# A change to a kernel

A Trainium2 kernel in raw Bass. Each change is traced through the code before it is run; then its result is given, and at the end why.

## The inputs

The reference program's inputs, by name, type and shape:

~~~text
L0_attn_x: float32 [4, 1024, 256]
L0_attn_l_q1: float32 [8]
L0_attn_l_k1: float32 [8]
L0_attn_l_q2: float32 [8]
L0_attn_l_k2: float32 [8]
L0_attn_wq: float32 [512, 256]
L0_attn_wk: float32 [512, 256]
L0_attn_wv: float32 [256, 256]
L0_attn_wo: float32 [256, 256]
L0_ffn_router_weight: float32 [8, 256]
L0_ffn_router_bias: float32 [8]
L0_ffn_gate_up_proj: float32 [8, 256, 512]
L0_ffn_gate_up_proj_bias: float32 [8, 512]
L0_ffn_down_proj: float32 [8, 256, 256]
L0_ffn_down_proj_bias: float32 [8, 256]
~~~

## The kernel

This version passes the check below. Parts that the changes do not touch are left out, as marked.

~~~python
import math
from contextlib import ExitStack
import concourse.bass as bass
from concourse import mybir
F32 = mybir.dt.float32
F32R = mybir.dt.float32r
BF16 = mybir.dt.bfloat16
U32 = mybir.dt.uint32
I32 = mybir.dt.int32
ALU = mybir.AluOpType
ACT = mybir.ActivationFunctionType
AX = mybir.AxisListType
B, S, D = 4, 1024, 256
NH, DH = 8, 32
T = B * S
E, I, LIMIT, ALPHA = 8, 256, 7.0, 1.702
# ... lines 17 to 22 stand in the diff
CT = CH // P
NCH = T // CH
QT = S // P
MASKED = -1.0e30
QKT = 2 * 2 * NH * DH // P
NIT = B * NH // 2
NQ = 2 * QT
TOP_K = 2
SLOT_TILES = T * TOP_K // P + E
KB_UNIT = 4
def credited(it, per, event):
    return (it + 1) * per + event + 1
NP = QT
# ... lines 36 to 39 left out
def long_q(p):
    return QT - 1 - p % (NP // 2)
# ... lines 42 to 75 left out
def absent(it, p):
    return isinstance(it, int) and (it == 0 and p < 0 or it == NIT - 1 and p >= NP)
def build(nc, x, wqk, wv, wo, lam, rw, rb, gu, gub, dn, dnb, out):
    with ExitStack() as ctx:
        def sb(name, shape, dt=F32, where=ctx):
            return where.enter_context(nc.sbuf_tensor(name, shape, dt))
        def sem(name):
            return ctx.enter_context(nc.semaphore(name))
        q_parts = nc.dram_tensor("q_parts", (NIT, 2, P, S), F32, kind="Internal").ap()
        k_parts = nc.dram_tensor("k_parts", (NIT, 2, P, S), F32, kind="Internal").ap()
        xn_dram = nc.dram_tensor("xn_dram", (T, D), F32, kind="Internal").ap()
        ids_dram = nc.dram_tensor("ids_dram", (SLOT_TILES * P, ID_WORDS), I32, kind="Internal").ap()
        y_dram = nc.dram_tensor("y_dram", (Y_ROWS, D), F32, kind="Internal").ap()
# ... lines 89 to 94 left out
        sum_strips = sb("sum_strips", [P, 2, 2, DH])
        VO = sb("VO", [P, NIT, QT, 2 * DH])
        d1_all = sb("d1_all", [P, B * NH, QT])
        lam_in = sb("lam_in", [P, 4, NH])
        lam_w = sb("lam_w", [P, 2, NH])
        lam_s = sb("lam_s", [P, 8])
        neg_lam = lam_s[:, 6:7]
        wo_sb = sb("wo_sb", [P, HC, D])
        weight = sb("weight", [P, T // P, TOP_K])
# ... lines 104 to 107 left out
        xs_first = sb("xs_first", [P, D])
# ... lines 109 to 117 left out
        before = routing(E * E).rearrange("p (e f) -> p e f", e=E)
# ... lines 119 to 130 left out
        def load_head(sp, it, u, Q, K):
            rows = slice(u * 2 * DH, (u + 1) * 2 * DH)
            for g in range(4):
                qp = q_parts[it, g % 2, rows, :].rearrange("(m d) t -> d m t", m=2)
                kp = k_parts[it, g // 2, rows, :].rearrange("(m d) t -> d m t", m=2)
                sp.dma_start(Q[g * DH:(g + 1) * DH, :, :].bitcast(F32), qp).then_inc(qk_loaded[u], 16)
                sp.dma_start(K[g * DH:(g + 1) * DH, :, :].bitcast(F32), kp).then_inc(qk_loaded[u], 16)
# ... lines 138 to 142 left out
        with ExitStack() as ph:
            wqk_sb = sb("wqk_sb", [P, HC, QKT * P], where=ph)
            wv_sb = sb("wv_sb", [P, HC, D + E], where=ph)
# ... lines 146 to 151 left out
            cmp = sb("cmp", [P, QT * E * E], where=ph)
            ranks = sb("ranks", [P, 3, QT, E], where=ph)
# ... lines 154 to 157 left out
            X = [sb(f"X{h}", [P, CT, D], where=ph) for h in range(2)]
            XN = [sb(f"XN{h}", [P, CT, D], where=ph) for h in range(2)]
# ... lines 160 to 203 left out
            with nc.Block(no_gpsimd_drain=True) as block:
                @block.gpsimd
                def _(pool):
# ... lines 207 to 241 left out
                    nc.gpsimd.tensor_scalar(count_128, count_f[:, 0:T // P], float(P), None, ALU.mult
                                            ).then_inc(consts_done, 1)
                @block.sync
                def _(sp):
# ... lines 246 to 249 left out
                    sp.dma_start(wv_sb[:, :, 0:D], wv.rearrange("(c p) n -> p c n", p=P)).then_inc(w_loaded, 16)
                    sp.dma_start(wv_sb[:, :, D:], rw.rearrange("(c p) n -> p c n", p=P)).then_inc(w_loaded, 16)
# ... lines 252 to 254 left out
                    xn_v = xn_dram.rearrange("(c t p) d -> c p t d", c=NCH, p=P)
# ... lines 256 to 267 left out
                    with sp.Fori(0, B - 1) as b:
# ... lines 269 to 283 left out
                def _(dve):
# ... lines 285 to 290 left out
                    def variance(b, h):
# ... lines 292 to 302 left out
                        nc.vector.tensor_scalar(ve[:], mv[:, :, 1], LN_EPS, None, ALU.add).then_inc(var_ready, 1)
                    def inverse_deviation(b, h):
# ... lines 305 to 307 left out
                        nc.vector.reciprocal(rs[:], sd[:]).then_inc(ln_step, 1)
                        dve.wait_ge(ln_step, credited(b, 2 * LN_OPS, base + 8))
                        nc.vector.tensor_tensor(nt[:], rs[:], rs[:], ALU.mult).then_inc(ln_step, 1)
                        dve.wait_ge(ln_step, credited(b, 2 * LN_OPS, base + 9))
                        nc.vector.tensor_tensor(nt[:], nt[:], ve[:], ALU.mult).then_inc(ln_step, 1)
                        dve.wait_ge(ln_step, credited(b, 2 * LN_OPS, base + 10))
                        nc.vector.tensor_scalar(nt[:], nt[:], -0.5, 1.5, ALU.mult, ALU.add).then_inc(ln_step, 1)
                        dve.wait_ge(ln_step, credited(b, 2 * LN_OPS, base + 11))
                        nc.vector.tensor_tensor(rs[:], rs[:], nt[:], ALU.mult).then_inc(ln_step, 1)
                    def normalise(b, h):
                        b, h = b + h // 2, h % 2
                        dve.wait_ge(ln_step, credited(b, 2 * LN_OPS, h * LN_OPS + 12))
                        dve.wait_ge(xn_stored[h], 16 * (b + 1))
                        dve.wait_ge(xnT_bank, credited(b, 4, 2 * h + 1 - 4))
                        for i in range(CT):
                            last = nc.vector.tensor_scalar(XN[h][:, i, :], X[h][:, i, :], mv[:, i, 0:1],
                                                           rs[:, i:i + 1], ALU.subtract, ALU.mult)
                        last.then_inc(xn_ready, 1)
# ... lines 326 to 332 left out
                    def rank(b):
# ... lines 334 to 338 left out
                        tiles = bass.ds(b * QT, QT)
                        dve.wait_ge(logits_ready, credited(b, 8, 7))
                        own = logits[:, tiles, :].unsqueeze(3).broadcast_to([P, QT, E, E])
                        other = logits[:, tiles, :].unsqueeze(2).broadcast_to([P, QT, E, E])
                        c4 = cmp[:, 0:QT * E * E].rearrange("p (t e f) -> p t e f", e=E, f=E)
                        c3 = cmp[:, 0:QT * E * E].rearrange("p (t k) -> p t k", t=QT)
                        then(nc.vector.tensor_tensor(c4, other, own, ALU.is_equal))
                        then(nc.vector.tensor_tensor(c3, c3, before.rearrange("p e f -> p (e f)").unsqueeze(1)
                                                     .broadcast_to([P, QT, E * E]), ALU.mult))
                        then(nc.vector.tensor_reduce(ranks[:, 0], c4, AX.X, ALU.add))
                        then(nc.vector.tensor_tensor(c4, other, own, ALU.is_gt))
                        then(nc.vector.tensor_reduce(ranks[:, 1], c4, AX.X, ALU.add))
                        then(nc.vector.tensor_tensor(ranks[:, 2], ranks[:, 0], ranks[:, 1], ALU.add))
# ... lines 352 to 354 left out
                        nc.vector.tensor_tensor(chosen_b[:, tiles, :], chosen[:, 0, tiles, :],
                                                chosen[:, 1, tiles, :], ALU.add).then_inc(chosen_ready, 1)
                        ck = cmp[:, 0:TOP_K * QT * E].rearrange("p (k t e) -> p k t e", k=TOP_K, e=E)
                        for k in range(TOP_K):
                            then(nc.vector.tensor_tensor(ck[:, k], chosen[:, k, tiles, :], logits[:, tiles, :],
                                                         ALU.mult))
                        then(nc.vector.tensor_reduce(top[:, 0:2, tiles], ck, AX.X, ALU.add))
                    def low_parts(b, h, tiles, then_normalise=False):
                        for i in tiles:
                            dve.wait_ge(hi_ready, credited(b, 2 * QKT, h * QKT + i))
                            scale = 1.0 / math.sqrt(DH) if i < QKT // 2 else 1.0
                            nc.vector.scalar_tensor_tensor(
                                out=PARTS[i][:, 1, :], in0=qkbank[i % 4], scalar=scale,
                                in1=PARTS[i][:, 0, :].bitcast(F32), op0=ALU.mult, op1=ALU.subtract
                            ).then_inc(lo_ready, 1)
                            if then_normalise and i in NORMALISE_AFTER:
                                (variance, inverse_deviation, normalise)[NORMALISE_AFTER.index(i)](b, h + 1)
                    def add_bias(b, h, tiles=range(CT)):
                        for i in tiles:
                            dve.wait_ge(v_ready, credited(b, 8, 4 * h + i))
                            nc.vector.tensor_tensor(logits[:, bass.ds(b * QT + h * CT + i, 1), :],
                                                    vbank[i % 2][:, D:D + E].unsqueeze(1),
                                                    rb_sb[:].unsqueeze(1), ALU.add).then_inc(logits_ready, 1)
                    variance(0, 0)
                    inverse_deviation(0, 0)
                    normalise(0, 0)
# ... lines 381 to 390 left out
                    nc.vector.tensor_tensor(lam_w[:], lam_in[:, 0:4:2, :], lam_in[:, 1:4:2, :], ALU.mult
                                            ).then_inc(lam_step, 1)
                    dve.wait_ge(lam_step, 1)
                    nc.vector.tensor_reduce(lam_s[:, 0:2], lam_w[:], AX.X, ALU.add).then_inc(lam_step, 1)
                    with dve.Fori(0, B - 1) as b:
# ... lines 396 to 417 left out
                    tokens, tiles, first, end, first_slot = (per_e[:, i] for i in range(5))
                    then(nc.vector.tensor_reduce(tokens, bank7[:, 0:NT * E].rearrange("p (t e) -> p e t", e=E), AX.X,
                                                 ALU.add))
                    low_parts(B - 1, 1, range(QKT // 2, QKT // 2 + 2))
                    ce = rcmp[:, 0:E * NT].rearrange("p (e t) -> p e t", e=E)
                    then(nc.vector.tensor_tensor(ce, tokens.unsqueeze(2).broadcast_to([P, E, NT]),
                                                 count_128.unsqueeze(1).broadcast_to([P, E, NT]), ALU.is_gt))
                    then(nc.vector.tensor_reduce(tiles, ce, AX.X, ALU.add))
                    cf = rcmp[:, 0:E * E].rearrange("p (e f) -> p e f", e=E)
                    then(nc.vector.tensor_tensor(cf, before, tiles.unsqueeze(1).broadcast_to([P, E, E]), ALU.mult))
                    then(nc.vector.tensor_reduce(first, cf, AX.X, ALU.add))
                    then(nc.vector.tensor_tensor(end, first, tiles, ALU.add))
                    nc.vector.tensor_scalar(first_slot, first, float(P), None, ALU.mult)
                    low_parts(B - 1, 1, range(QKT // 2 + 2, QKT))
                    cs = rcmp[:, 0:SLOT_TILES * E].rearrange("p (s e) -> p s e", e=E)
                    then(nc.vector.tensor_tensor(cs, end.unsqueeze(1).broadcast_to([P, SLOT_TILES, E]),
                                                 count_f.unsqueeze(2).broadcast_to([P, SLOT_TILES, E]), ALU.is_le))
                    then(nc.vector.tensor_reduce(rcmp[:, SLOT_TILES * E:], cs, AX.X, ALU.add))
# ... lines 436 to 441 left out
                    then(nc.vector.tensor_scalar(top[:, 3], top[:, 4], 1.0, None, ALU.add))
                    then(nc.vector.reciprocal(weight[:, :, 0], top[:, 3]))
                    then(nc.vector.tensor_tensor(weight[:, :, 1], weight[:, :, 0], top[:, 4], ALU.mult))
# ... lines 445 to 448 left out
                    nc.vector.tensor_scalar(neg_lam, lam_s[:, 4:5], -L_INIT, None, ALU.add
                                            ).then_inc(lam_step, 1)
                @block.scalar
                def _(act):
# ... lines 453 to 457 left out
                    def deviation(b, h):
                        b, h = b + h // 2, h % 2
                        act.wait_ge(var_ready, credited(b, 2, h))
                        nc.scalar.activation(sd[:], ve[:], ACT.Sqrt).then_inc(std_ready, 1)
# ... lines 462 to 473 left out
                    def high_parts(b, h, tiles, more=False):
                        for i in tiles:
                            act.wait_ge(qk_bank, credited(b, 2 * QKT, h * QKT + i))
                            act.wait_ge(parts_stored[i], 16 * (2 * b + h + 1))
                            scale = 1.0 / math.sqrt(DH) if i < QKT // 2 else 1.0
                            nc.scalar.mul(PARTS[i][:, 0, :], qkbank[i % 4], scale).then_inc(hi_ready, 1)
                            if i == NORMALISE_AFTER[1] and more:
                                deviation(b, h + 1)
                    def values_out(b, h, tiles=range(CT)):
                        for i in tiles:
                            act.wait_ge(v_bank, credited(b, 8, 4 * h + i))
                            nc.scalar.copy(VO[:, bass.ds(b * (NH // 2), NH // 2), h * CT + i, :],
                                           vbank[i % 2][:, 0:D].rearrange("p (j d) -> p j d", d=2 * DH)
                                           ).then_inc(v_ready, 1)
                    def chunk(b, h):
                        high_parts(b, h, range(QKT), more=True)
# ... lines 490 to 498 left out
                    with act.Fori(0, B - 1) as b:
# ... lines 500 to 509 left out
                def _(pe):
# ... lines 511 to 538 left out
                    def values(b, h, tiles=range(CT)):
                        pe.wait_ge(xnT_ready, credited(b, 4, 2 * h + 1))
                        for i in tiles:
                            pe.wait_ge(logits_ready, credited(b, 8, 4 * h + i - 2))
                            for c in range(HC):
                                last = nc.tensor.matmul(vbank[i % 2][:, 0:D + E],
# ... lines 545 to 554 left out
                    with pe.Fori(0, B - 1) as b:
# ... lines 556 to 567 left out
        dn_sb = sb("dn_sb", [P, HC, E, D])
        dnb_sb = sb("dnb_sb", [P, E, D])
        with ExitStack() as ph:
            Qs = [Qs_first, sb("Qs_second", [P, 2, S], F32R, where=ph)]
            Ks = [Ks_first, sb("Ks_second", [P, 2, S], F32R, where=ph)]
            Vj = [sb(f"Vj{u}", [P, QT, DH], where=ph) for u in range(2)]
# ... lines 574 to 576 left out
            Ob = [sb(f"Ob{i}", [P, P + 2 * DH], where=ph) for i in range(2)]
            dsum = [sb(f"dsum{u}", [P, QT, 2], where=ph) for u in range(2)]
            nmax = sb("nmax", [P, 2 * NQ], where=ph)
            sort_slot = sb("sort_slot", [P, NP // 2, TOP_K], U32, where=ph)
            sort_id = xs_first[:, D - NP * ID_WORDS:].bitcast(I32).rearrange(
# ... lines 582 to 585 left out
            d1_kept = sem("d1_kept")
# ... lines 587 to 598 left out
            short_exped = sem("short_exped")
# ... lines 600 to 622 left out
            def run_pairs(eng, ahead, frame):
                for p in range(-ahead, NP):
                    frame(0, p)
                with eng.Fori(1, NIT - 1) as it:
                    for p in range(NP):
                        frame(it, p)
                for p in range(NP):
                    frame(NIT - 1, p)
            with nc.Block(no_gpsimd_drain=True) as block:
                @block.sync
                def _(sp):
# ... lines 634 to 640 left out
                    def load_expert(e):
                        one = bass.ds(e, 1)
# ... lines 643 to 647 left out
                    with sp.Fori(0, FREE_EXPERTS) as it:
# ... lines 649 to 652 left out
                    with sp.Fori(FREE_EXPERTS, E) as it:
# ... lines 654 to 656 left out
                    with sp.Fori(E, SORT_ITS + 2) as it:
# ... lines 658 to 663 left out
                    with sp.Fori(SORT_ITS + 2, NIT - 1) as it:
# ... lines 665 to 667 left out
                def _(pool):
                    pool.sem_inc(vj_ready, 2)
                    pool.sem_inc(d1_kept, 2)
                    def copy_v(it, u):
                        pool.wait_ge(pv_done, credited(it, NP, NP // 2 * (u + 1) - 1 - NP))
                        nc.gpsimd.tensor_copy(Vj[u][:].unsqueeze(1), VO[:, bass.ds(it, 1), :, u * DH:(u + 1) * DH]
                                              ).then_inc(vj_ready, 1)
                    def keep_rows(it, p):
# ... lines 676 to 682 left out
                        nc.gpsimd.tensor_copy(
                            VO[:, bass.ds(of, 1), lo:hi + 1:hi - lo, h * DH:(h + 1) * DH],
# ... lines 685 to 695 left out
                    def double(src, span):
                        nc.gpsimd.tensor_copy(run[1 - src][:, 0:span, :], run[src][:, 0:span, :])
                        then(nc.gpsimd.tensor_tensor(run[1 - src][:, span:, :], run[src][:, span:, :],
                                                     run[src][:, 0:NT - span, :], ALU.add))
                    def slots_of_tokens():
                        then(nc.gpsimd.tensor_tensor(run[0][:], run[1][:], pre, ALU.add))
                        then(nc.gpsimd.tensor_tensor(run[1][:], run[0][:],
                                                     first_slot.unsqueeze(1).broadcast_to([P, NT, E]), ALU.add))
                    def slots_chosen():
                        for k in range(TOP_K):
                            then(nc.gpsimd.tensor_tensor(ck[:, k], chosen[:, k], run[1][:], ALU.mult))
                    def slots_kept():
                        cv = rcmp[:, 0:TOP_K * NT * E].rearrange("p (v e) -> p v e", e=E)
                        then(nc.gpsimd.tensor_tensor(cv[:, :, 0:4], cv[:, :, 0:4], cv[:, :, 4:8], ALU.add))
                        then(nc.gpsimd.tensor_tensor(cv[:, :, 0:2], cv[:, :, 0:2], cv[:, :, 2:4], ALU.add))
                        then(nc.gpsimd.tensor_tensor(cv[:, :, 0:1], cv[:, :, 0:1], cv[:, :, 1:2], ALU.add))
# ... lines 712 to 728 left out
                    def sort_ids(it, p):
                        if p == 0:
                            if not isinstance(it, int):
                                pool.wait_ge(ids_sorted, 16 * NP * (it - 1))
                            tiles = bass.ds((it - 1) * (NP // 2), NP // 2)
                            nc.gpsimd.tensor_copy(sort_slot[:], slot_of[:, tiles, :]).then_inc(row_slot_ready, 1)
                            nc.gpsimd.tensor_copy(sort_id, row_ids[:, tiles, :].unsqueeze(3).broadcast_to(
# ... lines 736 to 739 left out
                        for n in SORT_AT.get(p, ()):
                            i, k = n // TOP_K, n % TOP_K
                            pool.indirect_dma_start(ids_dram, bass.IndirectOffsetOnAxis(sort_slot[:, i, k:k + 1], 0),
                                                    sort_id[:, i, k, :], None).then_inc(ids_sorted, 16)
                    def tokens_of_slots():
                        pool.wait_ge(rows_known, 16)
                        for i, (row, token) in enumerate(((slot_rows, slot_tokens), (slot_tokens, slot_tokens))):
                            past = xs_first[:, 0:SLOT_TILES].bitcast(I32)
                            nc.gpsimd.tensor_scalar(past, row[:], T, T, ALU.is_ge, ALU.mult).then_inc(tokens_step, 1)
# ... lines 749 to 751 left out
                    def keep_d1(it, u):
# ... lines 753 to 755 left out
                        nc.gpsimd.tensor_copy(d1_all[:, bass.ds(it * 2 + u, 1), :],
                                              dsum[u][:, :, 0].unsqueeze(1)).then_inc(d1_kept, 1)
                    def iteration(it, after):
                        for p in range(NP):
# ... lines 760 to 765 left out
                            after(it, p)
# ... lines 767 to 769 left out
                    def first_rows(it, p):
                        if p == 1:
                            tokens_of_slots()
                            pool.indirect_dma_start(xs_first[:], None, xn_dram, bass.IndirectOffsetOnAxis(
# ... lines 774 to 777 left out
                    with pool.Fori(2, SORT_ITS + 1) as it:
                        iteration(it, sort_ids)
                    with pool.Fori(SORT_ITS + 1, NIT - 1) as it:
                        iteration(it, nothing)
                    iteration(NIT - 1, first_rows)
                    keep_rows(NIT - 1, NP)
# ... lines 784 to 824 left out
                def sum_rows(p):
                    return nc.tensor.matmul(ob[:, P:P + 2 * DH], Ob[p % 2][:, 0:P],
                                            sum_strips[:, layout(p), :, :].rearrange("p m d -> p (m d)"),
                                            start=True, stop=True, skip_group_check=True)
                def values(it, p):
# ... lines 830 to 839 left out
                    for first, final, g, k, i, kb in strips(p):
                        last = nc.tensor.matmul(
                            ob[DH * g:DH * (g + 1), 0:P], Vj[head][:, kb, :],
                            AT[unit(p, k) % 6][:, i * P:(i + 1) * P], start=first, stop=final,
                            tile_position=(0, DH * g), skip_group_check=True)
                    last.then_inc(pv_done, 1)
                @block.tensor
                def _(pe):
# ... lines 848 to 861 left out
                    pe.wait_ge(o_out, credited(NIT - 1, NP, NP - 1))
                    sum_rows(NP - 1).then_inc(pv_done, 1)
                def exp_long(it, p, m):
# ... lines 865 to 870 left out
                    if m == 0:
                        nc.scalar.wait_ge(turned, credited(it, UNITS, unit(p - LONG_PR, LONG1)))
                        if p % (NP // 2) == 0:
                            nc.scalar.wait_ge(d1_kept, credited(it, 2, head - 2))
                    nc.scalar.activation(long_probs(p)[:, m, 0:N], long_slot[m][:, 0:N], ACT.Exp,
                                         bias=nmax[:, 4 * p + m:4 * p + m + 1], scale=1.0,
                                         accum_out=dsum[head][:, q, m:m + 1]).then_inc(long_exped, 1)
                def exp_short(it, p, m):
# ... lines 879 to 886 left out
                    nc.scalar.activation(short_probs(p)[:, m, 0:N], short_at(p, m)[:, 0:N], ACT.Exp,
                                         bias=nmax[:, 4 * p + 2 + m:4 * p + 3 + m], scale=1.0,
# ... lines 889 to 898 left out
                def out_rows(it, p):
# ... lines 900 to 904 left out
                    nc.scalar.copy(Ob[p % 2][:], ob[:, 0:P + 2 * DH]).then_inc(o_out, 1)
                @block.scalar
                def _(act):
# ... lines 908 to 921 left out
                    act.wait_ge(pv_done, credited(NIT - 1, NP, NP))
                    act.wait_ge(o_kept, credited(NIT - 1, NP, NP - 2))
                    nc.scalar.copy(Ob[0][:, P:], ob[:, P:P + 2 * DH]).then_inc(o_out, 1)
# ... lines 925 to 948 left out
                def inverse(it, p):
# ... lines 950 to 954 left out
                    nc.vector.reciprocal(rec[:, 2 * p:2 * p + 2], both(dsum[head_of(p)][:, :, 1], p)
                                         ).then_inc(rec_done, 1)
                def ratio(it, p):
# ... lines 958 to 961 left out
                    nc.vector.scalar_tensor_tensor(out=coef[:, 2 * p:2 * p + 2],
                                                   in0=both(dsum[head_of(p)][:, :, 0], p), scalar=neg_lam,
                                                   in1=rec[:, 2 * p:2 * p + 2], op0=ALU.mult, op1=ALU.mult
                                                   ).then_inc(coef_done, 1)
                def combine_long(it, p):
# ... lines 967 to 972 left out
                    nc.vector.scalar_tensor_tensor(
                        out=probs[:, 0, 0:N], in0=probs[:, 1, 0:N], scalar=coef[:, 2 * p + 1:2 * p + 2],
                        in1=probs[:, 0, 0:N], op0=ALU.mult, op1=ALU.add).then_inc(long_combined, 1)
                def combine_short(it, p):
# ... lines 977 to 982 left out
                    nc.vector.scalar_tensor_tensor(
                        out=probs[:, 0, 0:N], in0=probs[:, 1, 0:N], scalar=coef[:, 2 * p:2 * p + 1],
                        in1=probs[:, 0, 0:N], op0=ALU.mult, op1=ALU.add).then_inc(short_combined, 1)
                @block.vector
                def _(dve):
# ... lines 988 to 990 left out
                    dve.sem_inc(coef_done, NP)
                    dve.sem_inc(long_combined, NP)
                    dve.sem_inc(short_combined, NP)
                    def frame(it, p):
                        max_short(it, p + 1, 1)
                        max_long(it, p + 2, 0)
                        inverse(it, p + 1)
                        combine_short(it, p)
                        ratio(it, p + 1)
                        max_short(it, p + 2, 0)
# ... lines 1001 to 1006 stand in the diff
            hid = [sb(f"hid{u}", [P, 2 * I], where=ph) for u in range(2)]
            gate_tanh = [sb(f"gate_tanh{u}", [P, I], where=ph) for u in range(2)]
            glu = [sb(f"glu{u}", [P, I], where=ph) for u in range(2)]
            up = [sb(f"up{u}", [P, I], where=ph) for u in range(2)]
            act_in = [sb(f"act_in{u}", [P, I], where=ph) for u in range(2)]
            act_T = [sb(f"act_T{u}", [P, HC, P], where=ph) for u in range(2)]
            ys = [sb(f"ys{u}", [P, D], where=ph) for u in range(2)]
            xs_turned = sem("xs_turned")
            xsT_ready = sem("xsT_ready")
            hid_bank = sem("hid_bank")
# ... lines 1017 to 1034 left out
            with nc.Block(no_gpsimd_drain=True) as block:
                @block.gpsimd
                def _(pool):
                    def rows_in(n):
                        pool.wait_ge(xs_turned, seen(n // 2 - 1, n % 2))
                        pool.indirect_dma_start(xs[n % 2][:], None, xn_dram, bass.IndirectOffsetOnAxis(
                            slot_tokens[:, n:n + 1], 0)).then_inc(xs_loaded[n % 2], 16)
                    def results_out(n):
                        pool.wait_ge(y_ready, seen(n // 2, n % 2))
                        pool.indirect_dma_start(y_dram, bass.IndirectOffsetOnAxis(slot_rows[:, n:n + 1], 0),
                                                ys[n % 2][:], None).then_inc(y_stored[n % 2], 16)
                    pool.indirect_dma_start(xs[1][:], None, xn_dram, bass.IndirectOffsetOnAxis(
                        slot_tokens[:, 1:2], 0)).then_inc(xs_loaded[1], 16)
                    for u in range(2):
# ... lines 1049 to 1058 stand in the diff
                    registers = [eng.alloc_register(f"expert{n}") for n in range(4)]
                    def load(i):
                        eng.load(registers, expert_rows[0:1, bass.ds(i, 1), :].rearrange("p o n -> p (o n)"))
                        return [bass.RuntimeValue.of_register_unchecked(r, min_val=0, max_val=E - 1)
                                for r in registers]
                    return load
                def there(it, n):
                    return not isinstance(it, int) or 0 <= 2 * it + n < SLOT_TILES
                def run_steps(eng, step, load=None):
                    load = load or (lambda it: None)
                    step(0, 0, load(0))
                    with eng.Fori(0, NIT3 - 2) as it:
# ... lines 1071 to 1086 left out
                def gate_and_up(it, n, experts_of):
# ... lines 1088 to 1093 left out
                    for c in range(HC):
                        last = nc.tensor.matmul(hbank[u], xsT[u][:, c, :],
                                                gu_sb[:, c, bass.ds(e, 1), :].rearrange("p o n -> p (o n)"),
# ... lines 1097 to 1108 left out
                def down(it, n, experts_of):
# ... lines 1110 to 1115 left out
                    for c in range(HC):
                        last = nc.tensor.matmul(ybank[u][:, 0:D], act_T[u][:, c, :],
                                                dn_sb[:, c, bass.ds(e, 1), :].rearrange("p o n -> p (o n)"),
# ... lines 1119 to 1143 left out
                def gate_curve(it, n):
# ... lines 1145 to 1149 left out
                    nc.scalar.activation(gate_tanh[u][:], hid[u][:, 0:I], ACT.Tanh, scale=ALPHA / 2
# ... lines 1151 to 1171 left out
                def hidden(it, n, experts_of):
# ... lines 1173 to 1177 left out
                    nc.vector.tensor_tensor(hid[u][:], hbank[u],
                                            gub_sb[:, bass.ds(e, 1), :].rearrange("p o n -> p (o n)"), ALU.add
# ... lines 1180 to 1187 left out
                def activate(it, n):
# ... lines 1189 to 1192 left out
                    nc.vector.scalar_tensor_tensor(out=glu[u][:], in0=gate_tanh[u][:], scalar=1.0,
                                                   in1=hid[u][:, 0:I], op0=ALU.add, op1=ALU.mult
# ... lines 1195 to 1200 left out
                    nc.vector.scalar_tensor_tensor(out=act_in[u][:], in0=up[u][:], scalar=1.0, in1=glu[u][:],
                                                   op0=ALU.add, op1=ALU.mult).then_inc(act_ready, 1)
                def output(it, n, experts_of):
# ... lines 1204 to 1209 left out
                    nc.vector.scalar_tensor_tensor(out=ys[u][:], in0=ybank[u][:, 0:D], scalar=0.5,
                                                   in1=dnb_sb[:, bass.ds(e, 1), :].rearrange("p o n -> p (o n)"),
                                                   op0=ALU.mult, op1=ALU.add).then_inc(y_ready, 1)
# ... lines 1213 to 1216 left out
                    load = expert_loader(dve)
                    hidden(0, 0, load(0))
                    gate(0, 0)
                    def step(it, n, e):
                        activate(it, n)
                        hidden(it, n + 1, e)
                        gate(it, n + 1)
                        output(it, n - 1, e)
                    run_steps(dve, step, load)
        with ExitStack() as ph:
# ... lines 1227 to 1234 stand in the diff
            On = sb("On", [P, CT, D], where=ph)
            OnT = sb("OnT", [P, CT, HC, P], where=ph)
            ff = [sb(f"ff{h}", [P, CT, D], where=ph) for h in range(2)]
            ft = [sb(f"ft{h}", [P, CT, D], where=ph) for h in range(2)]
            xr_loaded = [sem(f"xr_loaded{h}") for h in range(2)]
# ... lines 1240 to 1250 stand in the diff
            att_bank = sem("att_bank")
            ff_half = sem("ff_half")
            ff_ready = sem("ff_ready")
            ft_ready = sem("ft_ready")
            silu_ready = sem("silu_ready")
            gated = sem("gated")
            res_ready = sem("res_ready")
            stored = [sem(f"stored{h}") for h in range(2)]
# ... lines 1259 to 1265 stand in the diff
                    x_v = x.rearrange("(b h t p) d -> b h p t d", b=B, h=2, p=P)
                    out_v = out.rearrange("(b h t p) d -> b h p t d", b=B, h=2, p=P)
                    y_v = y_dram[0:TOP_K * T, :].rearrange("(k b h t p) d -> k b h p t d", k=TOP_K, b=B, h=2, p=P)
                    def load_y(b, h):
                        for k in range(TOP_K):
                            sp.dma_start(yg[h][:, :, k, :], y_v[k, b, h]).then_inc(y_loaded[h], 16)
                    def load_x(b, h):
                        sp.dma_start(xr[h][:], x_v[b, h]).then_inc(xr_loaded[h], 16)
                    def store(b, h):
                        sp.wait_ge(res_ready, credited(b, 2, h))
# ... lines 1276 to 1279 left out
                    with sp.Fori(0, B - 1) as b:
                        for h in range(2):
                            sp.wait_ge(ff_ready, credited(b, 2, h))
                            load_y(b + 1, h)
                            store(b, h)
                            sp.wait_ge(stored[h], 16 * (b + 1))
                            load_x(b + 1, h)
                    for h in range(2):
                        store(B - 1, h)
                    for h in range(2):
# ... lines 1290 to 1314 stand in the diff
                        pe.sem_inc(s, 4)
                    def project(b, h):
                        pe.wait_ge(on_ready, credited(b, 4, 2 * h + 1))
                        for k in range(2):
                            pe.wait_ge(onT_ready, credited(b, 4, 2 * h + k - 2))
                            for t in range(HT):
                                for c in range(HC):
                                    n = t * HC + c
                                    last = nc.tensor.transpose(tbank[k][:, n * P:(n + 1) * P],
                                                               On[:, k * HT + t, c * P:(c + 1) * P], ident[:])
                            last.then_inc(on_turned, 1)
                        pe.wait_ge(gated, credited(b, 2, h - 1))
                        for k in range(2):
                            pe.wait_ge(onT_ready, credited(b, 4, 2 * h + k))
                            for t in range(HT):
                                for c in range(HC):
                                    last = nc.tensor.matmul(wbank[k][:, t * D:(t + 1) * D],
                                                            OnT[:, k * HT + t, c, :], wo_sb[:, c, :],
                                                            start=(c == 0), stop=(c == HC - 1))
                            last.then_inc(att_bank, 1)
                    with pe.Fori(0, B) as b:
                        for h in range(2):
                            project(b, h)
# ... lines 1338 to 1348 stand in the diff
                        act.wait_ge(picked, credited(b, 2, h))
                        for i in range(CT):
# ... lines 1351 to 1361 stand in the diff
                    def turned_out(b, h):
                        act.wait_ge(att_bank, credited(b, 4, 2 * h - 1))
                        for k in range(2):
                            act.wait_ge(on_turned, credited(b, 4, 2 * h + k))
# ... lines 1366 to 1409 stand in the diff
                            last = nc.vector.scalar_tensor_tensor(
# ... lines 1411 to 1419 stand in the diff
                                to = On[:, :, j * 2 * DH:(j + 1) * 2 * DH].rearrange(
                                    "p t (a c) -> p t a c", c=GROUP)
                                o4 = VO[:, bass.ds(b * (NH // 2) + j, 1), h * CT:(h + 1) * CT, :].rearrange(
                                    "p o t (a c) -> p (o t) a c", c=GROUP)
                                r4 = root[:, j, :].rearrange("p (t a) -> p t a", t=CT).unsqueeze(3).broadcast_to(
                                    [P, CT, 2 * DH // GROUP, GROUP])
                                last = nc.vector.tensor_tensor(to, o4, r4, ALU.mult)
                            last.then_inc(on_ready, 1)
                    def finish(b, h):
                        dve.wait_ge(ft_ready, credited(b, 2, h))
                        nc.vector.scalar_tensor_tensor(out=ft[h][:], in0=ft[h][:], scalar=1.0, in1=ff[h][:],
                                                       op0=ALU.add, op1=ALU.mult).then_inc(silu_ready, 1)
                        dve.wait_ge(silu_ready, credited(b, 2, h))
                        for k in range(2):
                            dve.wait_ge(att_bank, credited(b, 4, 2 * h + k))
                            part = ft[h][:, k * HT:(k + 1) * HT, :].rearrange("p t d -> p (t d)")
                            last = nc.vector.tensor_tensor(part, part, wbank[k][:], ALU.mult)
                        last.then_inc(gated, 1)
# ... lines 1438 to 1444 stand in the diff
    import numpy as np
    import concourse.bacc as bacc
    from concourse.bass_utils import run_bass_kernel_spmd
    def heads(w):
        return np.asarray(w).reshape(2, NH, DH, D).transpose(3, 1, 0, 2).reshape(D, 2 * NH * DH)
    arrays = {
        "x": np.asarray(L0_attn_x).reshape(T, D),
        "wqk": np.concatenate([heads(L0_attn_wq), heads(L0_attn_wk)], axis=1),
        "wv": np.asarray(L0_attn_wv).T,
        "wo": np.asarray(L0_attn_wo).T,
# ... lines 1455 to 1457 left out
        "gu": np.asarray(L0_ffn_gate_up_proj).reshape(E, D, I, 2).transpose(1, 0, 3, 2).reshape(D, E, 2 * I),
# ... lines 1459 to 1466 left out
    out = nc.dram_tensor("out", (T, D), F32, kind="ExternalOutput").ap()
    build(nc, *args, out)
    r = run_bass_kernel_spmd(nc, [arrays], core_ids=[0])
    return r.results[0]["out"].reshape(B, S, D)
~~~

## The check

Each version is built for the chip and then run in the instruction-level simulator with its race detector on. The run must end, and the outputs must be finite and agree with the reference within bounds. A version can fail by a data race, a semaphore race, a deadlock, NaN or inf, wrong values, a read of memory that it has not written, or a refusal by the build. The simulator fills memory that was never written with NaN and refuses most reads of bytes that still belong to an earlier tile.

## Change 1, to the kernel above

~~~diff
--- before.py
+++ after.py
@@ -17,6 +17,7 @@
 L_INIT = 0.8 - 0.6 * math.exp(-0.3 * 1)
 LN_EPS, RMS_EPS = 1e-5, 1e-6
 GROUP = DH // NH
+HALF_GAIN = math.sqrt(GROUP) * (1.0 - L_INIT) / 2
 P = 128
 HC = D // P
 CH = 512
@@ -1001,6 +1002,8 @@
                         max_long(it, p + 2, 1)
                         combine_long(it, p + 1)
                     run_pairs(dve, 2, frame)
+        eps_all = sb("eps_all", [P, NCH, CT * NH])
+        eps_step = sem("eps_step")
         with ExitStack() as ph:
             xs = [xs_first, sb("xs_second", [P, D], where=ph)]
             xsT = [sb(f"xsT{u}", [P, HC, P], where=ph) for u in range(2)]
@@ -1049,10 +1052,21 @@
                         pool.dma_start(ys[u][:], xn_dram[0:P, :]).then_inc(y_stored[u], 16)
                     for n in range(2, AHEAD):
                         rows_in(n)
+                    def eps_terms(c):
+                        d1 = d1_all[:, c // 2 * NH:(c // 2 + 1) * NH, c % 2 * CT:(c % 2 + 1) * CT].rearrange(
+                            "p (j u) t -> p j u t", u=2)
+                        nc.gpsimd.tensor_tensor(eps_all[:, c, :].rearrange("p (j t u) -> p j u t", t=CT, u=2),
+                                                d1, d1, ALU.mult).then_inc(eps_step, 1)
+                        if c == NCH - 1:
+                            pool.wait_ge(eps_step, NCH)
+                            nc.gpsimd.tensor_scalar(eps_all[:], eps_all[:], GROUP * RMS_EPS / HALF_GAIN ** 2, None, ALU.mult
+                                                    ).then_inc(eps_step, 1)
                     for n in range(SLOT_TILES):
                         if n + AHEAD < SLOT_TILES:
                             rows_in(n + AHEAD)
                         results_out(n)
+                        if n < NCH:
+                            eps_terms(n)
                     for u in range(2):
                         pool.wait_ge(y_stored[u], 16 * (NIT3 + 1))
                 def expert_loader(eng):
@@ -1227,8 +1241,7 @@
             xr = [sb(f"xr{h}", [P, CT, D], where=ph) for h in range(2)]
             yg = [sb(f"yg{h}", [P, CT, TOP_K, D], where=ph) for h in range(2)]
             yw = [sb(f"yw{h}", [P, CT, TOP_K], where=ph) for h in range(2)]
-            d1x = sb("d1x", [P, NH, CT], where=ph)
-            d1e = sb("d1e", [P, NH // 2, CT, 2], where=ph)
+            minus_half = sb("minus_half", [P, 1], where=ph)
             sq = sb("sq", [P, NH // 2, CT * 2 * DH], where=ph)
             square_sum = sb("square_sum", [P, NH // 2, CT * 2 * DH // GROUP], where=ph)
             root = sb("root", [P, NH // 2, CT * 2 * DH // GROUP], where=ph)
@@ -1240,11 +1253,9 @@
             picked = sem("picked")
             y_loaded = [sem(f"y_loaded{h}") for h in range(2)]
             sq_ready = sem("sq_ready")
-            d1_step = sem("d1_step")
             summed = sem("summed")
             ms_ready = sem("ms_ready")
             root_ready = sem("root_ready")
-            recip_ready = sem("recip_ready")
             on_ready = sem("on_ready")
             on_turned = sem("on_turned")
             onT_ready = sem("onT_ready")
@@ -1259,7 +1270,6 @@
             tbank = [bank[2][:, 0:CH], bank[2][:, CH:]]
             wbank = [bank6, bank7]
             HT = CT // 2
-            half_gain = math.sqrt(GROUP) * (1.0 - L_INIT) / 2
             with nc.Block(no_gpsimd_drain=True) as block:
                 @block.sync
                 def _(sp):
@@ -1290,25 +1300,37 @@
                         sp.wait_ge(stored[h], 16 * B)
                 @block.gpsimd
                 def _(pool):
-                    pool.sem_inc(picked, 2)
-                    with pool.Fori(0, B) as b:
+                    for s in (picked, ms_ready, root_ready):
+                        pool.sem_inc(s, 2)
+                    def pick(b, h):
+                        pool.wait_ge(ff_ready, credited(b, 2, h - 2))
+                        c = b * QT + h * CT
+                        nc.gpsimd.tensor_copy(yw[h][:], weight[:, bass.ds(c, CT), :]).then_inc(picked, 1)
+                    def inverse_root(b, h):
+                        pool.wait_ge(summed, credited(b, 2, h))
+                        per_head = square_sum[:].rearrange("p j (n a) -> p (j n) a", a=DH // GROUP)
+                        nc.gpsimd.tensor_tensor(
+                            per_head, per_head, eps_all[:, bass.ds(2 * b + h, 1), :].rearrange("p o n -> p (o n)")
+                            .unsqueeze(2).broadcast_to([P, CT * NH, DH // GROUP]), ALU.add).then_inc(ms_ready, 1)
+                        pool.wait_ge(ms_ready, credited(b, 2, h))
+                        pool.wait_ge(on_ready, credited(b, 4, 2 * h - 1))
+                        nc.gpsimd.tensor_tensor(root[:].rearrange("p j a -> p (j a)"),
+                                                square_sum[:].rearrange("p j a -> p (j a)"),
+                                                minus_half[:].broadcast_to([P, CT * D // GROUP]), ALU.pow
+                                                ).then_inc(root_ready, 1)
+                    nc.gpsimd.memset(minus_half[:], -0.5).then_inc(eps_step, 1)
+                    pool.wait_ge(eps_step, NCH + 2)
+                    for h in range(2):
+                        pick(0, h)
+                    inverse_root(0, 0)
+                    with pool.Fori(0, B - 1) as b:
                         for h in range(2):
-                            pool.wait_ge(ff_ready, credited(b, 2, h - 2))
-                            c = b * QT + h * CT
-                            nc.gpsimd.tensor_copy(yw[h][:], weight[:, bass.ds(c, CT), :]).then_inc(picked, 1)
+                            inverse_root(b + (h + 1) // 2, (h + 1) % 2)
+                            pick(b + 1, h)
+                    inverse_root(B - 1, 1)
                 def outputs(b, h):
                     return VO[:, bass.ds(b * (NH // 2), NH // 2), h * CT:(h + 1) * CT, :].rearrange(
                         "p j t d -> p j (t d)")
-                def run_chunks(eng, first, second):
-                    def batch(b, more):
-                        for h in range(2):
-                            if more or h == 0:
-                                first(b + (h + 1) // 2, (h + 1) % 2)
-                            second(b, h)
-                    first(0, 0)
-                    with eng.Fori(0, B - 1) as b:
-                        batch(b, True)
-                    batch(B - 1, False)
                 @block.tensor
                 def _(pe):
                     for s in (on_turned, att_bank):
@@ -1338,11 +1360,11 @@
                 @block.scalar
                 def _(act):
                     act.sem_inc(onT_ready, 4)
-                    for s in (sq_ready, ff_half, root_ready, ft_ready):
+                    for s in (sq_ready, ff_half, ft_ready):
                         act.sem_inc(s, 2)
                     def squares(b, h):
-                        act.wait_ge(ms_ready, credited(b, 2, h - 1))
-                        nc.scalar.activation(sq[:], outputs(b, h), ACT.Square).then_inc(sq_ready, 1)
+                        act.wait_ge(summed, credited(b, 2, h - 1))
+                        nc.scalar.activation(sq[:], outputs(b, h), ACT.Square, scale=1.0 / HALF_GAIN).then_inc(sq_ready, 1)
                     def first_expert(b, h):
                         act.wait_ge(res_ready, credited(b, 2, h - 2))
                         act.wait_ge(y_loaded[h], 16 * TOP_K * (b + 1))
@@ -1351,11 +1373,7 @@
                             last = nc.scalar.activation(ff[h][:, i, :], yg[h][:, i, 0, :], ACT.Copy,
                                                         scale=yw[h][:, i, 0:1])
                         last.then_inc(ff_half, 1)
-                    def curves(b, h):
-                        act.wait_ge(on_ready, credited(b, 4, 2 * h - 1))
-                        act.wait_ge(ms_ready, credited(b, 2, h))
-                        nc.scalar.activation(root[:], square_sum[:], ACT.Sqrt, scale=1.0 / half_gain ** 2
-                                             ).then_inc(root_ready, 1)
+                    def silu_curve(b, h):
                         act.wait_ge(res_ready, credited(b, 2, h - 2))
                         act.wait_ge(ff_ready, credited(b, 2, h))
                         nc.scalar.activation(ft[h][:], ff[h][:], ACT.Tanh, scale=0.5).then_inc(ft_ready, 1)
@@ -1366,44 +1384,30 @@
                             nc.scalar.copy(OnT[:, k * HT:(k + 1) * HT, :, :].rearrange("p t c n -> p (t c n)"),
                                            tbank[k]).then_inc(onT_ready, 1)
                     squares(0, 0)
-                    first_expert(0, 0)
-                    curves(0, 0)
+                    turned_out(0, 0)
                     def batch(b, more):
                         for h in range(2):
                             after = (b + (h + 1) // 2, (h + 1) % 2)
                             if more or h == 0:
                                 squares(*after)
-                            turned_out(b, h)
+                            first_expert(b, h)
+                            silu_curve(b, h)
                             if more or h == 0:
-                                first_expert(*after)
-                                curves(*after)
+                                turned_out(*after)
                     with act.Fori(0, B - 1) as b:
                         batch(b, True)
                     batch(B - 1, False)
                 @block.vector
                 def _(dve):
-                    for s in (on_ready, d1_step):
-                        dve.sem_inc(s, 4)
-                    for s in (summed, ms_ready, recip_ready, ff_ready, silu_ready, gated, res_ready):
+                    dve.sem_inc(on_ready, 4)
+                    for s in (summed, ff_ready, silu_ready, gated, res_ready):
                         dve.sem_inc(s, 2)
-                    def normalise(b, h):
-                        nc.vector.tensor_copy(d1x[:], d1_all[:, bass.ds(b * NH, NH), h * CT:(h + 1) * CT]
-                                              ).then_inc(d1_step, 1)
-                        dve.wait_ge(d1_step, credited(b, 4, 2 * h))
-                        d1p = d1x[:].rearrange("p (j u) t -> p j u t", u=2)
-                        nc.vector.tensor_tensor(d1e[:].rearrange("p j t u -> p j u t"), d1p, d1p, ALU.mult
-                                                ).then_inc(d1_step, 1)
+                    def group_sums(b, h):
                         dve.wait_ge(sq_ready, credited(b, 2, h))
                         dve.wait_ge(root_ready, credited(b, 2, h - 1))
                         nc.vector.tensor_reduce(square_sum[:], sq[:].rearrange("p j (a c) -> p j a c", c=GROUP), AX.X,
                                                 ALU.add).then_inc(summed, 1)
-                        dve.wait_ge(d1_step, credited(b, 4, 2 * h + 1))
-                        dve.wait_ge(summed, credited(b, 2, h))
-                        per_head = square_sum[:].rearrange("p j (n a) -> p (j n) a", a=DH // GROUP)
-                        nc.vector.scalar_tensor_tensor(
-                            out=per_head, in0=d1e[:].rearrange("p j t u -> p (j t u)").unsqueeze(2)
-                            .broadcast_to([P, CT * NH, DH // GROUP]), scalar=GROUP * RMS_EPS, in1=per_head,
-                            op0=ALU.mult, op1=ALU.add).then_inc(ms_ready, 1)
+                    def both_experts(b, h):
                         dve.wait_ge(ff_half, credited(b, 2, h))
                         dve.wait_ge(y_loaded[h], 16 * TOP_K * (b + 1))
                         for i in range(CT):
@@ -1411,9 +1415,8 @@
                                 out=ff[h][:, i, :], in0=yg[h][:, i, 1, :], scalar=yw[h][:, i, 1:2],
                                 in1=ff[h][:, i, :], op0=ALU.mult, op1=ALU.add)
                         last.then_inc(ff_ready, 1)
+                    def scaled_rows(b, h):
                         dve.wait_ge(root_ready, credited(b, 2, h))
-                        nc.vector.reciprocal(root[:], root[:]).then_inc(recip_ready, 1)
-                        dve.wait_ge(recip_ready, credited(b, 2, h))
                         dve.wait_ge(on_turned, credited(b, 4, 2 * h - 1))
                         for k in range(2):
                             for j in range(2 * k, 2 * k + 2):
@@ -1438,7 +1441,20 @@
                         dve.wait_ge(gated, credited(b, 2, h))
                         dve.wait_ge(xr_loaded[h], 16 * (b + 1))
                         nc.vector.tensor_tensor(xr[h][:], ft[h][:], xr[h][:], ALU.add).then_inc(res_ready, 1)
-                    run_chunks(dve, normalise, finish)
+                    def batch(b, more):
+                        for h in range(2):
+                            after = (b + (h + 1) // 2, (h + 1) % 2)
+                            if more or h == 0:
+                                group_sums(*after)
+                            both_experts(b, h)
+                            if more or h == 0:
+                                scaled_rows(*after)
+                            finish(b, h)
+                    group_sums(0, 0)
+                    scaled_rows(0, 0)
+                    with dve.Fori(0, B - 1) as b:
+                        batch(b, True)
+                    batch(B - 1, False)
 def kernel(L0_attn_x, L0_attn_l_q1, L0_attn_l_k1, L0_attn_l_q2, L0_attn_l_k2, L0_attn_wq, L0_attn_wk, L0_attn_wv,
            L0_attn_wo, L0_ffn_router_weight, L0_ffn_router_bias, L0_ffn_gate_up_proj, L0_ffn_gate_up_proj_bias,
            L0_ffn_down_proj, L0_ffn_down_proj_bias):
~~~

### Trace

1. The diff, in order.
- `HALF_GAIN` becomes a module constant and the local `half_gain` goes.
- `eps_all` [P, 8, 32] and semaphore `eps_step` are new, placed before the expert phase.
- Pool's expert block gains `eps_terms(c)` for n = 0..7.
- The last phase drops `d1x` and `d1e` and adds `minus_half` [P, 1].
- `d1_step` and `recip_ready` go.
- Pool gets `pick` and `inverse_root`, and credits `picked`, `ms_ready` and `root_ready`. `run_chunks` goes.
- ACT scales the squares, loses the Sqrt, and reorders its batch.
- DVE splits `normalise` into `group_sums`, `both_experts` and `scaled_rows`, in a new batch order.

2. Constants. `GROUP = DH // NH` is 4 and is defined above `HALF_GAIN`, as is `L_INIT`. CH = 512 gives CT = 4 and NCH = 8. `eps_all` takes 8*32*4 = 1024 bytes per partition. The last phase sheds `d1x` and `d1e`, 128 bytes each. Growth is small; the full total cannot be formed from the printed lines.

3. Is the arithmetic equal? Formerly root = 1/sqrt((ss + d1²·GROUP·eps)/half_gain²). Now `scale=1.0 / HALF_GAIN` inside Square gives ss/HG². The table holds d1²·`GROUP * RMS_EPS / HALF_GAIN ** 2`. Their sum to the power -0.5 is the same number. Both terms are nonnegative, and they vanish together only where the old reciprocal would also be infinite.

4. Layout of `eps_terms`. For c = 5: heads 16..23, tiles 4..7, so batch 2, half 1. The reader takes `bass.ds(2 * b + h, 1)` = 5. The input splits as j = 4, u = 2, t = 4; the output view is `(j t u) -> p j u t`, 32 elements. In `per_head`, a = 8 and each j row has 64 groups, so n = 8 runs over (t, u), and (j n) is ordered j, t, u. They match. Each AP has three free dimensions, like the `c4` operands elsewhere.

5. Counts on `eps_step`. Eight increments for c = 0..7; at c = 7 Pool waits for 8, then the in-place `tensor_scalar` makes 9. In the last block the memset makes 10, and `pool.wait_ge(eps_step, NCH + 2)` asks for 10. Every writer of `eps_all` and `minus_half` has therefore finished before `inverse_root(0, 0)`. The range n < 8 lies inside `SLOT_TILES` = 72.

6. Does Pool read `d1_all` before its writes land? The writes are `keep_d1`, also on Pool, in the attention block. Batch 3's last heads are first read at c = 6, after seven `results_out` waits. The Trainium skill says that consecutive Pool instructions do not order different cores, but that core k serves its own 16 partitions. This elementwise read takes each partition from the core that wrote it. Whether the attention block ends with a wait on `d1_kept` is left out (lines 784 on), so the detector's view of the last writes is not fully closed by a printed line. The old reader was another engine in a later block.

7. `eps_all` lies after `dnb_sb`, where attention-phase buffers such as `Qs_second` lay. Its first write comes after a block boundary and after Pool's `y_ready` wait for tile 0, so it follows expert work.

8. Operand legality. `tensor_tensor` with `ALU.pow` runs on Pool with fp32 SBUF operands only, so the ban on PSUM is kept. `square_sum` has 4*64 = 256 elements and `minus_half` broadcasts to CT*D//GROUP = 256. All start at partition 0. The Trainium skill does not say which engines carry pow; nothing printed forbids it.

9. Start of the last block. ACT `squares(0,0)` wants `summed` ≥ 2, credited by DVE. DVE `group_sums(0,0)` wants `sq_ready` 3 and `root_ready` 2; Pool's `sem_inc` supplies the latter. `summed` becomes 3. Pool adds, `ms_ready` becomes 3, and its own wait of 3 is met. It then wants `on_ready` credited(0,4,-1) = 4, the initial credit. Pow makes `root_ready` 3. DVE `scaled_rows(0,0)` wants 3 and `on_turned` 4, then takes `on_ready` to 6. PE transposes at 6.

10. Reuse of the chain buffers.
- `sq`: the next Square waits for `summed` of the previous chunk, its only reader.
- `square_sum`: the next reduce waits for `root_ready` credited(b,2,h-1), after pow.
- `root`: pow waits for `on_ready` credited(b,4,2h-1), both halves of the previous `scaled_rows`.
- `On`: `scaled_rows` waits for `on_turned` of the previous chunk.

The removed waits in `curves` on `on_ready` and `ms_ready` are replaced by those in `inverse_root`; the reciprocal and its semaphore vanish together.

11. Can the new orders form a cycle? Trip (0,0):
- ACT: squares(0,1) wants `summed` 3, present. first_expert(0,0) wants `picked`, done by Pool's prologue. silu_curve(0,0) wants `ff_ready` 3. turned_out(0,1) comes last.
- DVE: group_sums(0,1), both_experts(0,0) after `ff_half`, scaled_rows(0,1), finish(0,0).
- Pool: inverse_root(0,1) needs only `summed` 4 and `on_ready` 6; pick(1,0) then needs `ff_ready` 3.
- PE: matmuls of (0,0) use the prologue's turned_out(0,0) and the `gated` credit 2. Transposes of (0,1) follow `on_ready` 8 and feed ACT's turned_out(0,1). Matmuls of (0,1) need `gated` 3 from finish(0,0), and inside it that increment waits on other engines only for ft_ready(0,0) and att_bank(0,0).

No cycle appears.

12. Middle trip, b = 1, h = 1. DVE group_sums(2,0) needs root(1,1); Pool computed it at the h = 0 trip. both_experts(1,1) needs pick(1,1), issued at the end of Pool's b = 0 trip once `ff_ready`(0,1) arrived. Pool waits for `ff_ready`(1,0) in pick(2,0), which DVE issued earlier, then runs inverse_root(2,0). scaled_rows(2,0) can proceed.

13. Last trip. Pool's b = 2 gives inverse_root(3,0) and pick(3,1); the tail is inverse_root(3,1). That is eight roots and eight picks. DVE and ACT `batch(B - 1, False)` run the lookahead only for h = 0, giving (3,1). Eight chunks each; PE runs eight.

14. `yw`, `ff`, `ft`, `yg`. `pick(b+1,h)` waits for `ff_ready`(b,h), following both readers of `yw[h]`, since DVE waited for `ff_half`. `first_expert` and `silu_curve` keep the `res_ready` h-2 waits covering `ff` and `ft`. SP reloads `yg` after `ff_ready` and `xr` after the store.

15. `OnT` and PSUM. `turned_out` keeps its wait for `att_bank` of the previous chunk before overwriting `OnT`. PE waits for `onT_ready` of the same half before rewriting `tbank[k]`, and for `gated` before `wbank`. Moving turned_out alters none of these.

16. Weighing: no printed fault. The riskiest new access is Pool rewriting `root` while DVE may still read it; `pool.wait_ge(on_ready, credited(b, 4, 2 * h - 1))` closes it. Residual doubts are pow's acceptance on Pool and the unseen end of the attention block. The version is expected to pass.

Verdict before the run: it passes the check (chance of passing: 84 in 100).

### Result

The version failed with a data race.

~~~text
RaceCondition: Single-core race (core 0)
READ(d1_all) without proper synchronization with prior op WRITE(d1_all) which is Pool instruction #325, but this READ is only synchronized with Pool instructions through #323.
Prior Instruction I-2484 :  PL TensorCopy wait:S[short_exped]>=272 out=[dt.float32@d1_all_set+248:[[256, 128], [1, 8]]] in=[dt.float32@dsum1_set:[[16, 128], [2, 8]]]  update:S[d1_kept]++1
Current Instruction I-4842 :  PL TensorTensor out=[dt.float32@eps_all_set+192:[[256, 128], [8, 4], [1, 2], [2, 4]]] in=[dt.float32@d1_all_set+192:[[256, 128], [8, 8], [1, 4]], dt.float32@d1_all_set+192:[[256, 128], [8, 8], [1, 4]]] op=AluOpType.mult  update:S[eps_step]++1
~~~

## Trying a fix

Step 6 of the trace left this open. The `c = 6` read in `eps_terms` covers heads 24 to 31, tiles 0 to 3, which includes element 248 of `d1_all`. Pool #325 writes that element and raises `d1_kept`, while the read is covered only through #323. A Pool wait for the final count, 2 + 2 * 16 = 34, is missing.

~~~diff
--- before.py
+++ after.py
@@ -1053,4 +1053,5 @@
                     for n in range(2, AHEAD):
                         rows_in(n)
+                    pool.wait_ge(d1_kept, credited(NIT - 1, 2, 1))
                     def eps_terms(c):
                         d1 = d1_all[:, c // 2 * NH:(c // 2 + 1) * NH, c % 2 * CT:(c % 2 + 1) * CT].rearrange(
~~~

The wait asks for `credited(NIT - 1, 2, 1)` = 34: two initial credits and one increment from each of 32 `keep_d1` copies. It stands before all eight reads, so `c = 7` is covered too. Every increment was issued earlier on Pool, so the count can be reached unless a left-out line lowers it. No space is added. The last block, with `ALU.pow` on Pool and its new orders, has not yet been checked and is the main remaining risk. Chance of passing: 85 in 100.

The patched version passed the check.

The run confirms that a wait for 34 on `d1_kept` removes the race and that the last block, `ALU.pow` on Pool included, passes the check; the patched version was not run on a chip. The try rests partly on left-out lines, since the calls of `keep_d1` are not printed. That the run ended shows that the count reaches 34, and the quiet race detector shows that the wait covers the last write. The patch cures the fault. It orders somewhat more than needed: c = 0 to 5 read no head of batch 3, and the wait also stands before the loop's first `rows_in` and `results_out`. The change is kept whole.

## Why change 1 failed

The rule comes from the message: under this check, issue order on Pool does not count as completion, so a Pool read of bytes that an earlier Pool instruction wrote needs a wait that covers that instruction's completion, directly or through a chain of waits, or an explicit drain on Pool between the two. The only printed wait on `d1_kept` in the failing version, in `exp_long`, reaches at most `credited(it, 2, head - 2)` = 32.

Before the change, DVE read `d1_all` in the last block. No printed wait on `d1_kept` covers the last heads of that read either.

On a chip harm is unlikely (not run). Both operands start at partition 0, so by the Trainium skill's GPSIMD page each core reads only partitions it wrote itself, and seven `results_out` waits intervene. The page's stale-read warning concerns a different core's partitions.

The trace in hindsight. Step 6 reached the right place, c = 6 and "Batch 3's last heads", but did not settle it. It relied on each core serving its own 16 partitions, which bears on the chip, in a check that also tracks completion between Pool instructions. It then left the remaining doubt to a possible wait in left-out lines. The seven `results_out` waits were counted correctly, but they wait on `y_ready`, and nothing printed shows that this carries the completion of the last `keep_d1`.

The printed lines gave the count to make: the increments of `d1_kept` end above what the `exp_long` wait asks for, and the new code adds no wait on it. The change itself shows the needed habit: `pool.wait_ge(eps_step, NCH)` stands between two Pool instructions on the same partitions.

Step 16 then ranked the rewrite of `root` as the riskiest access, although a printed wait closes it, and treated the unclosed read as a residual doubt. The chain of counts in steps 9 to 13 holds, and the patched version passes with it unchanged.

To carry over. When a read moves to Pool, the engine that also wrote the buffer, count the writer's semaphore to its last increment and find a wait that reaches it, or a chain of waits on other semaphores that carries the same completion to the reader, or an explicit drain on Pool between write and read; under this check neither Pool's issue order nor shared core ownership replaces such a wait or drain.
